# A change to a kernel

A Trainium2 kernel in raw Bass. Each change is traced through the code before it is run; then its result is given, and at the end why.

## The inputs

From the reference program:

~~~python
kernel_name = 'mk_flamingo_gated_d1_seqx_r4_e9f7d0'
~~~

The reference program's inputs, by name, type and shape:

~~~text
x: float32 [4, 512, 256]
ctx_1024: float32 [4, 512, 256]
mask_Bx1xSxS2_ik1: int32 [4, 1, 512, 512]
g_xattn: float32 [1]
g_ffn: float32 [1]
L0_xattn_adj: float32 [512, 512]
L0_xattn_Wq: float32 [256, 256]
L0_xattn_bq: float32 [256]
L0_xattn_Wk: float32 [256, 256]
L0_xattn_bk: float32 [256]
L0_xattn_Wv: float32 [256, 256]
L0_xattn_bv: float32 [256]
L0_xattn_Wo: float32 [256, 256]
L0_xattn_bo: float32 [256]
L0_ffn_gate_w: float32 [8, 256]
L0_ffn_w1: float32 [8, 256, 1024]
L0_ffn_b1: float32 [8, 1024]
L0_ffn_w2: float32 [8, 1024, 256]
L0_ffn_b2: float32 [8, 256]
~~~

## The kernel

This version passes the check below. Parts that the changes do not touch are left out, as marked.

~~~python
from contextlib import ExitStack
import concourse.bass as bass
from concourse import mybir
ALU = mybir.AluOpType
ACT = mybir.ActivationFunctionType
AX = mybir.AxisListType
F32 = mybir.dt.float32
BF16 = mybir.dt.bfloat16
I32 = mybir.dt.int32
ds = bass.ds
P = 128
EPS = 1e-5
SHUT = 1e28
BIG = 3e38
K_PARTS = (3, 3, 2)
PAIRS = sum(K_PARTS)
def build(nc, x, ctx_in, mask, g_xattn, g_ffn, adj, Wq, bq, Wk, bk, Wv, bv, Wo, bo,
          gate_w, w1, b1, w2, b2, out):
    B, S, E = x.shape
    X, _, DFF = w1.shape
    D = P // PAIRS
    H = E // D
    QT = S // P
    EC = E // P
    FC = DFF // P
    TOK = B * S
    NT = TOK // P
    SLOTS = NT + X - 1
    SLOTS_R = SLOTS + SLOTS % 2
    KNOWN = TOK - TOK // B
    EARLY = -(-(KNOWN - X * (P - 1)) // P)
    LATE = SLOTS - EARLY
    LATE_R = SLOTS_R - EARLY
    EROWS = 3
    EOUT = 4
    assert LATE % 2 == 0
    HG = 4
    NG = H // HG
    QH = 2
    GROUPS = QH * NG
    QPG = QT // QH
    TPG = QPG * HG
    TILES = GROUPS * TPG
    HALF = S // QH
    VW = 32
    NQ = P // (HG * D)
    assert (D, H, E, S) == (16, 16, 256, 512)
    NB = 6
    NS = 3
    NTB = 2
    LT = 4
    LE = 4
    LP = LE + 1
    LO = LP + QT
    LAG = LO + 1
    FIRST_ACT = (5, PAIRS, 0, 0)
    ACT_SHIFTS = (3, 6)
    def act_shifts(n):
        return n // 8 * len(ACT_SHIFTS) + sum(1 for i in range(n % 8) if i in ACT_SHIFTS)
    def pool_shifts(n):
        return n - act_shifts(n)
    def before(n, bufs):
        t = n % TILES
        if t >= bufs:
            return n - bufs
        if n < TILES:
            return None
        return n - t - 1 - (TILES - 1 - t) % bufs
    PRO = ["Wq", "Wk", "small", "next x", "next x", "next ctx", "next ctx", "next q", "next k", "next q", "next k",
           "Wv", "Wo", "gate"]
    PRE = len(PRO)
    FIRST_NEXT = PRO.index("next x")
    NEXT = 8
    TAIL_A = [(15, "heads", 0), (18, "heads", 1), (23, "turn", 0), (25, "turn", 1), (29, "out", 0),
              (33, "out", 1), (38, "normed", 0), (41, "normed", 1), (43, "gate", (0, 1)), (51, "rank", 0)]
    USES = sorted([(10, "values", 0), (11, "values", 1)] + TAIL_A
                  + [(12, "next x", 0), (14, "next x", 1), (17, "next ctx", 0), (19, "next ctx", 1),
                     (21, "next q", 0), (26, "next k", 0), (30, "next q", 1), (35, "next k", 1)]
                  + [(45, "heads", 2), (46, "heads", 3), (50, "turn", 2), (52, "turn", 3), (53, "out", 2),
                     (56, "out", 3), (61, "normed", 2), (63, "gate", (2,)), (64, "normed", 3),
                     (66, "gate", (3,))], key=lambda use: use[0])
    LAST_USES = sorted([(10, "values", 0), (11, "values", 1), (13, "heads", 0), (14, "heads", 1), (16, "turn", 0),
                        (18, "turn", 1), (20, "out", 0), (22, "out", 1), (27, "normed", 0), (29, "normed", 1),
                        (31, "gate", (0, 1)), (39, "rank", 0), (45, "heads", 2), (46, "heads", 3), (48, "turn", 2),
                        (50, "turn", 3), (52, "out", 2), (54, "out", 3), (59, "normed", 2), (61, "gate", (2,)),
                        (62, "normed", 3), (64, "gate", (3,))], key=lambda use: use[0])
    NEXT_USES = [(k, w, a) for k, w, a in USES if w.startswith("next")]
    ACT_AT, VE_AT, ACT_QK_AT, VE_QK_AT = 1, 1, 2, 3
    OUT_STATS_AT = VE_AT + 1
    OUT_RSTD = ({32: 0, 36: 1, 56: 2, 59: 3}, {23: 0, 25: 1, 55: 2, 57: 3})
    ROW_STEPS = ({36: 0, 39: 1, 59: 2, 63: 3}, {25: 0, 27: 1, 57: 2, 59: 3})
    SHIFT_STEP, EXP_STEP, PICK_STEPS = (45, 33), (46, 34), ((47, 48, 49), (35, 36, 37))
    STATS_STEPS, RSTD_STEP, NORM_STEPS = (61, 62, 64, 65), 66, (67, 69, 71, 73)
    CAST_STEPS = {n + VE_QK_AT + 1: (i, w, a) for i, (n, w, a) in enumerate(USES)
                  if w in ("next q", "next k")}
    SPLIT_STEPS = {n + 1: use for n, use in CAST_STEPS.items()}
    SLOT_STEPS, SCATTERED_STEP = ((53, 55, 57, 59), (41, 43, 45, 47)), (72, 60)
    TABLE_STEPS = (41, 42, 43, 44, 45, 48, 49, 50, 51, 52, 57, 58)
    INDEX_STEP = TILES - 2
    ABS_STEPS = {29: 0, 34: 1, 40: 2, 45: 3}
    SHUT_STEPS = {31: 0, 36: 1, 44: 2, 48: 3}
    MASK_STEPS, LATE_MASK_STEPS = {42: 0, 44: 1}, {13: 2, 15: 3}
    WV_STEP, WO_STEP, GATE_STEP, FIRST_NORM_STEPS = 2, 4, 6, (2, 3, 4, 5)
    assert min(USES)[0] >= LAG and max(USES)[0] + 3 < LAG + TILES
    PER = len(USES)
    LAST_SHIFT = len(LAST_USES) - PER
    assert PER % 2 == 0 and len(NEXT_USES) == NEXT
    def at_step(uses, n):
        return [(i, w, a) for i, (k, w, a) in enumerate(uses) if k == n]
    def ready(b, i):
        return b * PER + (PRE + i + 1)
    def free(b, i):
        return b * (PER // 2) + (PRE + i) // 2
    def first_next(j):
        return FIRST_NEXT + j - PRE
    def setup_at(what):
        return PRO.index(what) - PRE
    with ExitStack() as st:
        def sb(name, shape, dt=F32):
            return st.enter_context(nc.sbuf_tensor(name, shape, dt))
        def sem(name):
            return st.enter_context(nc.semaphore(name))
# ... lines 123 to 128 left out
        w1s = pt_flat.rearrange("p (u k f) -> p u k f", u=4, k=EC)
        prob = sb("prob", [P, NB, S])
        negmax = sb("negmax", [P, NB])
        vals = sb("vals", [P, QT, H, VW])
        o_sb = sb("o_sb", [P, NG, QH, HALF])
# ... lines 134 to 148 left out
        rstd = sb("rstd", [P, QT])
        early = prob[:].rearrange("p n s -> p (n s)")
        rowsm = early[0:X * FC, 3 * E:3 * E + P]
        rowsq = early[0:2 * EC, 4 * E:4 * E + P]
# ... lines 153 to 215 left out
        bank = [st.enter_context(nc.psum_tensor(f"bank{i}", [P, 512], F32)) for i in range(8)]
        sc_bank, tr_bank, pv_bank, sp_bank = bank[0:NS], bank[NS:NS + NTB], bank[5], bank[6:8]
        x1_d = nc.dram_tensor("x1_d", [TOK + 1, E], F32, kind="Internal").ap()
        xn_d = nc.dram_tensor("xn_d", [TOK + 1, E], F32, kind="Internal").ap()
        slot_d = nc.dram_tensor("slot_d", [X * TOK + P, 2], I32, kind="Internal").ap()
# ... lines 221 to 227 left out
        (s_small, s_gatew, s_bcast, s_x, s_ctx, s_mask, s_const, s_m, s_stat, s_mv, s_rstd,
         s_xn, s_p0, s_rest, s_p1, s_parts, s_stack, s_adjm, s_penal, s_v, s_score,
         s_xT, s_masked, s_shact, s_shpool, s_trans, s_cact, s_abs, s_pv, s_osb, s_tg, s_vinit) = [
            sem(n) for n in (
                "small", "gatew", "bcast", "x", "ctx", "mask", "const", "m", "stat", "mv",
# ... lines 233 to 260 left out
        def xg_bank(u):
            return bank[0][:, u * E:(u + 1) * E]
        def h_bank(u, c):
            return bank[1 + 2 * u + c // 4][:, (c % 4) * P:(c % 4 + 1) * P]
        def y_bank(u):
            return bank[5 + u][:, 0:E]
        def early_y_bank(s):
            return y_bank(0 if s == 1 else s % 2)
        block = st.enter_context(nc.Block())
        def wait_apart(eng, s, value):
            eng.wait_ge(s, value)
            eng.sem_inc(s_waited[eng is nc.vector], 1)
        FIRST = 16 * 2 * PAIRS
        STACKED = NQ * FIRST
        def place_of(h):
            m, near = divmod(h, H // EC)
            return near * EC + m
        def stack_in(eng, par, t, g, m0, m1, ranks, done):
            pairs = [(q, k) for q, n in enumerate(K_PARTS) for k in range(n)]
            for rank in ranks:
                a = pairs[rank][t]
                eng.dma_start(
                    stack[rank:P:PAIRS, par, t, g * HG * EC:(g + 1) * HG * EC].rearrange(
                        "p o (h m) s -> p (o h) m s", m=EC)[:, :, m0:m1].rearrange("p h m s -> p h (m s)"),
                    parts[g * (P // NQ):(g + 1) * (P // NQ), t, a, m0:m1].rearrange("p m s -> p (m s)")).then_inc(done, 16)
        def tile_of(n):
            g, r = divmod(n % TILES, TPG)
            qh, hg = divmod(g, NG)
            q2, j = divmod(r, HG)
            return g, qh * QPG + q2, q2, hg * HG + j, j
        @block.sync
        def _(sp):
            def load_w(n):
                sp.dma_start(wraw[:, n], (Wq, Wk, Wv, Wo)[n].rearrange("(m p) e -> p m e", p=P)
                             ).then_inc(s_wraw[n], 16)
# ... lines 296 to 321 left out
            def load_xres(t, u):
                sp.dma_start(xres[:, u], xt_v[ds(t, 1)].rearrange("b p e -> p (b e)")).then_inc(t_x[u], 16)
            def rows_out(b, t, k):
                u = k % 2
                sp.wait_ge(t_row, b * 4 + k + 1)
                sp.dma_start(x1_d[ds((t + u) * P, P), :], rows[:, u, 0:E]).then_inc(t_out[u], 16)
                sp.dma_start(xn_d[ds((t + u) * P, P), :], rows[:, u, E:2 * E]).then_inc(t_out[u], 16)
            def next_xres(b, nxt, k):
                sp.wait_ge(t_x1, b * 4 + k + 1)
                if nxt is not None:
                    load_xres(nxt + k % 2, k % 2)
            def rows_free(b, k):
                for u in range(2):
                    sp.wait_ge(t_out[u], b * 64 + (16 * k + 32))
                    sp.wait_ge(t_x2T, b * 4 + k + u + 1)
                    sp.sem_inc(t_rowfree, 1)
            def tail_pair(b, t, k, nxt):
                for u in range(2):
                    next_xres(b, nxt, k + u)
                for u in range(2):
                    rows_out(b, t, k + u)
                rows_free(b, k)
            def load_x(b):
                sp.wait_ge(s_xT, (b - 1) * 4 + 2)
                sp.dma_start(xin[:], x_v[ds(b, 1)].rearrange("b p t e -> p (b t) e")).then_inc(s_x, 16)
            def load_ctx(b):
                sp.wait_ge(s_xT, (b - 1) * 4 + 4)
                sp.dma_start(cin[:], c_v[ds(b, 1)].rearrange("b p t e -> p (b t) e")).then_inc(s_ctx, 16)
# ... lines 350 to 368 left out
            def load_w2(e):
                sp.dma_start(w2s[:, e], w2[e].rearrange("(c p) f -> p c f", p=P)).then_inc(r_w2, 16)
# ... lines 371 to 378 left out
            def early_w1(s):
                u = s % len(ew1)
                e = sp.value_load(eid[0:1, s:s + 1], min_val=0, max_val=X - 1)
                sp.dma_start(ew1[u], w1_v[ds(e, 1)].rearrange("x p k f -> p (x k) f")).then_inc(e_w1[u], 16)
# ... lines 383 to 404 left out
            rows_free(B, 0)
            def load_slots(j, v, after=None):
                at = sp.value_load(base_i[0:1, ds(j + EARLY, 1)], min_val=0, max_val=X * TOK)
                if after is not None:
                    sp.wait_ge(f_xt, after + EARLY)
                sp.dma_start(slots[:, ds(j + EARLY, 1), :].rearrange("p s a -> p (s a)"),
                             slot_d[ds(at, P), :]).then_inc(r_slots[v], 16)
            def load_w1(j, v, after=None):
                e = sp.value_load(eid[0:1, ds(j + EARLY, 1)], min_val=0, max_val=X - 1)
                if after is not None:
                    sp.wait_ge(f_h, FC * (after + EARLY))
                sp.dma_start(w1s[:, v], w1_v[ds(e, 1)].rearrange("x p k f -> p (x k) f")).then_inc(f_w1[v], 16)
# ... lines 417 to 431 left out
        def _(po):
# ... lines 433 to 440 left out
            def norm(b):
                wait_apart(po, s_mv, b * QT + QT)
                po.tensor_scalar(mv[:, :, 1], mv[:, :, 1], EPS, None, ALU.add).then_inc(s_eps, 1)
                po.wait_ge(s_eps, b + 1)
                po.tensor_tensor(rstd[:], mv[:, :, 1], minus_half[:], ALU.pow).then_inc(s_rstd, 1)
# ... lines 446 to 454 left out
            def numbers(dst, width, step, base):
                nonlocal n
                po.wait_ge(s_const, n)
                po.iota(iot[:, 0:width], pattern=[[step, width]], base=base,
                        channel_multiplier=0).then_inc(s_const, 1)
                po.wait_ge(s_const, n + 1)
                po.tensor_copy(dst, iot[:, 0:width]).then_inc(s_const, 1)
                n += 2
# ... lines 463 to 481 left out
            def mask(b, qt):
                wait_apart(po, s_penal, b * QT + qt + 1)
                po.tensor_tensor(adjm[:, qt], adjr[:, qt], maski[:, qt].bitcast(F32), ALU.subtract
                                 ).then_inc(s_adjm, 1)
            def cast(b, i, t, m):
                wait_apart(po, s_md[i % 2], free(b, i) + 1)
                po.tensor_copy(parts[:, t, 1, m], rest[:]).then_inc(s_p1, 1)
            def split(t, m, nxt):
                po.wait_ge(s_p1, nxt * 4 + (2 * m + t + 1))
                po.tensor_tensor(parts[:, t, 2, m], rest[:], parts[:, t, 1, m], ALU.subtract).then_inc(s_parts, 1)
# ... lines 492 to 495 left out
            def tail_rstd(b, k):
                u = k % 2
                wait_apart(po, t_mv, b * 4 + k + 1)
                po.tensor_scalar(mv2[:, u, 1:2], mv2[:, u, 1:2], EPS, None, ALU.add).then_inc(t_eps, 1)
                po.wait_ge(t_eps, b * 4 + k + 1)
                po.tensor_tensor(rstd2[:, u:u + 1], mv2[:, u, 1:2], minus_half[:, 0:1],
                                 ALU.pow).then_inc(t_rstd, 1)
            def pairs(b):
                po.tensor_copy(pair[:, :, 0], ids[:, ds(b, 1), :].rearrange("p b t -> p (b t)")).then_inc(r_ids, 1)
                po.wait_ge(r_ids, b + 1)
                po.wait_ge(r_wt, b + 1)
                wait_apart(po, r_pair, b + 1)
            def to_slots(t):
                po.indirect_dma_start(slot_d, bass.IndirectOffsetOnAxis(ap=posi[:, t:t + 1], axis=0),
                                      pair[:, t], None, bounds_check=X * TOK - 1,
                                      oob_is_err=False).then_inc(r_scat, 16)
            def slots_written(b):
                po.wait_ge(r_scat, b * (16 * QT) + 16 * QT)
                po.sem_inc(r_free, 1)
            def early_index():
                wait_apart(po, e_slots, 16 * EARLY)
                po.tensor_copy(eidx[:], slots[:, 0:EARLY, 0]).then_inc(e_idx, 1)
                wait_apart(po, e_idx, 1)
            def early_normed(s):
                if s >= EROWS:
                    wait_apart(po, f_xt, s - EROWS + 1)
                po.indirect_dma_start(erow[s % EROWS][1], None, xn_d,
                                      bass.IndirectOffsetOnAxis(ap=eidx[:, s:s + 1], axis=0)
                                      ).then_inc(e_row[s % EROWS], 16)
            def early_x(s):
                if s >= EROWS:
                    wait_apart(po, f_out, s - EROWS + 1)
                po.indirect_dma_start(erow[s % EROWS][0], None, x1_d,
                                      bass.IndirectOffsetOnAxis(ap=eidx[:, s:s + 1], axis=0)
                                      ).then_inc(e_x1[s % EROWS], 16)
            def early_scatter(s):
                wait_apart(po, f_out, s + 1)
                po.indirect_dma_start(out_v, bass.IndirectOffsetOnAxis(ap=eidx[:, s:s + 1], axis=0),
                                      eout[:, s % EOUT], None, bounds_check=TOK - 1,
                                      oob_is_err=False).then_inc(e_sc[s % EOUT], 16)
            def step(b, n, last=False):
                if (n < TILES or not last) and n % 8 not in ACT_SHIFTS:
                    m = n % TILES % NB
                    wait_apart(po, s_masked, b * TILES + n + 1)
                    po.tensor_scalar(prob[:, m], prob[:, m], -1.0, negmax[:, m:m + 1], ALU.mult, ALU.add
                                     ).then_inc(s_shpool, 1)
                if n in OUT_RSTD[last]:
# ... lines 543 to 595 left out
            def gather_normed(j, i, v):
                wait_apart(po, r_slots[v], i * 16 + 16)
                po.tensor_copy(gidx[:, v:v + 1], slots[:, ds(j + EARLY, 1), 0]).then_inc(f_gi, 1)
                wait_apart(po, f_gi, j + 1)
                po.indirect_dma_start(rows[:, v, E:2 * E], None, xn_d,
                                      bass.IndirectOffsetOnAxis(ap=gidx[:, v:v + 1], axis=0)
                                      ).then_inc(f_row[v], 16)
            def gather_x(j, i, v):
                po.tensor_copy(xidx[:, v:v + 1], slots[:, ds(j + EARLY, 1), 0]).then_inc(f_xi, 1)
                wait_apart(po, f_xi, j + 1)
                po.indirect_dma_start(rows[:, v, 0:E], None, x1_d,
                                      bass.IndirectOffsetOnAxis(ap=xidx[:, v:v + 1], axis=0)
                                      ).then_inc(f_x1[v], 16)
            def scatter_index(j, v):
                po.tensor_copy(sidx[:, v:v + 1], slots[:, ds(j + EARLY, 1), 0]).then_inc(f_si, 1)
            def scatter(j, v):
                wait_apart(po, f_si, j + 1)
                po.indirect_dma_start(out_v, bass.IndirectOffsetOnAxis(ap=sidx[:, v:v + 1], axis=0),
                                      orow[:, v], None, bounds_check=TOK - 1,
                                      oob_is_err=False).then_inc(f_sc[v], 16)
            def scattered(i, v):
                po.wait_ge(f_sc[v], i * 16 + 16)
                po.sem_inc(f_free, 1)
# ... lines 619 to 624 left out
            def hand_on(j, i, v, gi, first=False, more=True):
                if more:
                    wait_apart(po, f_xt, j + (EARLY + 1))
                    gather_normed(j + 2, gi, v)
                scatter_index(j, v)
                if not first:
                    scattered(i, 1 - v)
                wait_apart(po, f_out, j + (EARLY + 1))
                if more:
                    gather_x(j + 2, gi, v)
                scatter(j, v)
# ... lines 636 to 640 left out
            for j in range(LATE - 2, LATE):
                hand_on(j, (j - 1) // 2, j % 2, None, more=False)
        @block.tensor
        def _(pe):
            def bank_free(b, i):
                k = PRE + i
                if b > 0 or k >= 2:
                    pe.wait_ge(s_md[k % 2], free(b, i))
                return sp_bank[k % 2]
            pe.wait_ge(s_const, 3)
            def turn_w(w, i):
                pe.wait_ge(s_wraw[w], 16)
                o = bank_free(0, i)
                for k in range(EC):
                    for m in range(EC):
                        mm = pe.transpose(o[:, k * E + m * P:k * E + (m + 1) * P],
                                          wraw[:, w, m, k * P:(k + 1) * P], ident[:])
                mm.then_inc(s_m, 1)
            def keep_busy(n):
                for _ in range(n):
                    pe.matmul(bank[0][:, 0:2 * P], ones[:], ident[:].bitcast(BF16), start=True, stop=True)
# ... lines 662 to 671 left out
            def turn_in(b, i, src, k):
                o = bank_free(b, i)
                for t in range(QT):
                    mm = pe.transpose(o[:, t * P:(t + 1) * P], src[:, t, k * P:(k + 1) * P], ident[:])
                mm.then_inc(s_m, 1)
            def project(b, i, w, src, m, k):
                o = bank_free(b, i) if k == 0 else sp_bank[i % 2]
                mm = pe.matmul(o[:], wT[:, w, k, m * P:(m + 1) * P], src[:, k],
                               start=k == 0, stop=k == EC - 1)
                if k == EC - 1:
                    mm.then_inc(s_m, 1)
# ... lines 683 to 699 left out
            def next_rest(b, i, what, k):
                if what == "next q":
                    project(b, i, 0, xT, k, 1)
                if what == "next k":
                    project(b, i, 1, cT, k, 1)
            def values(b, i, h):
                o = bank_free(b, i)
                for t in range(2):
                    for k in range(EC):
                        mm = pe.matmul(o[:, t * E:(t + 1) * E], cT[:, k, (2 * h + t) * P:(2 * h + t + 1) * P],
                                       wT[:, 2, k], start=k == 0, stop=k == EC - 1)
                mm.then_inc(s_m, 1)
# ... lines 712 to 716 left out
                        pe.matmul(o[:, QT * X:(QT + 1) * X], ones[:], onehot[:, t], start=t == 0,
                                  stop=t == QT - 1)
                    pe.matmul(o[:, 0:QT * X], ltri[:], onehot[:].rearrange("p t x -> p (t x)"), start=True,
                              stop=False)
                    for t in range(QT - 1):
                        for t2 in range(t + 1, QT):
                            mm = pe.matmul(o[:, t2 * X:(t2 + 1) * X], ones[:], onehot[:, t], start=False,
                                           stop=t == QT - 2)
                    mm.then_inc(s_m, 1)
                    return
                if what == "gate":
                    pe.wait_ge(t_x2T, b * 4 + k[-1] + 1)
                    o = bank_free(b, i)
                    for j, kk in enumerate(k):
                        for c in range(EC):
                            mm = pe.matmul(o[:, j * X:(j + 1) * X], x2T[:, kk % 2, c], gateT[:, c],
                                           start=c == 0, stop=c == EC - 1)
                    mm.then_inc(s_m, 1)
                    return
                u = k % 2
                if what == "heads":
                    o = bank_free(b, i)
                    for a in range(NG):
                        mm = pe.transpose(o[:, a * P:(a + 1) * P], o_sb[:, a, int(k < 2), u * P:(u + 1) * P],
                                          ident[:])
                if what == "turn":
                    pe.wait_ge(t_attn, b * 4 + k + 1)
                    o = bank_free(b, i)
                    for c in range(EC):
                        mm = pe.transpose(o[:, c * P:(c + 1) * P], attn[:, u, c * P:(c + 1) * P], ident[:])
                if what == "out":
                    pe.wait_ge(t_atT, b * 4 + k + 1)
                    o = bank_free(b, i)
                    for c in range(EC):
                        mm = pe.matmul(o[:, 0:E], atT[:, u, c], wT[:, 3, c], start=c == 0, stop=c == EC - 1)
                if what == "normed":
                    pe.wait_ge(t_row, b * 4 + k + 1)
                    o = bank_free(b, i)
                    for c in range(EC):
                        mm = pe.transpose(o[:, c * P:(c + 1) * P], rows[:, u, E + c * P:E + (c + 1) * P],
                                          ident[:])
                mm.then_inc(s_m, 1)
            def scores(b, par, n):
                g, qt, q2, h, j = tile_of(n)
                m = n % TILES % NS
                if before(n, NS) is not None:
                    pe.wait_ge(s_masked, b * TILES + (before(n, NS) + 1))
                q = stack[:, par, 0, place_of(h), qt * P:(qt + 1) * P].rearrange("p o q -> p (o q)")
                k = stack[:, par, 1, place_of(h), :].rearrange("p o q -> p (o q)")
                pe.matmul(sc_bank[m][:], q, k, start=True, stop=True).then_inc(s_score, 1)
            def transposes(b, n):
                if n % 8 in ACT_SHIFTS:
                    pe.wait_ge(s_shact, b * act_shifts(TILES) + act_shifts(n + 1))
                else:
                    pe.wait_ge(s_shpool, b * pool_shifts(TILES) + pool_shifts(n + 1))
                if n >= NTB:
                    pe.wait_ge(s_cact, b * TILES + (n - NTB + 1))
                for c in range(QT):
                    mm = pe.transpose(tr_bank[n % NTB][:, c * P:(c + 1) * P], prob[:, n % TILES % NB, c * P:(c + 1) * P],
                                      ident[:])
                mm.then_inc(s_trans, 1)
            def weigh(b, g, c):
                if c == 0:
                    pe.wait_ge(s_cact, b * TILES + TPG * (g + 1))
                    pe.wait_ge(s_osb, b * GROUPS + (g + 2))
                hg = g % NG
                for j in range(HG):
                    mm = pe.matmul(pv_bank[32 * j:32 * j + 32, (g % 2) * HALF:(g % 2 + 1) * HALF],
                                   vals[:, c, hg * HG + j, :], pt[:, g % 2, c, j, :],
                                   start=c == 0, stop=c == QT - 1)
                if c == QT - 1:
                    mm.then_inc(s_pv, 1)
            def step(b, n, uses, last=False):
                if n < TILES or not last:
                    if n < NG * TPG and n % TPG == 0 and b == 0:
                        pe.wait_ge(s_first[n // TPG], FIRST)
                    if n == TILES:
                        pe.wait_ge(s_stack, b * STACKED + STACKED)
                    scores(b, ds((b + n // TILES) % 2, 1), n)
                if LT <= n and (n < TILES + LT or not last):
                    transposes(b, n - LT)
                if n >= LP + TPG and (n - LP) % TPG in (0, 2):
                    g, c = divmod(n - LP - TPG, TPG)
                    if g == 0 and c == 0:
                        pe.wait_ge(s_v, b * 2 + 2)
                    weigh(b, g, c)
                    weigh(b, g, c + 1)
                for i, what, k in at_step(uses, n - 1):
                    if what.startswith("next"):
                        next_rest(b, i, what, k)
                for i, what, k in at_step(uses, n):
                    if what == "heads" and k == 2:
                        pe.wait_ge(s_osb, b * GROUPS + (NG + 2))
                    if what == "values":
                        values(b, i, k)
                    elif what.startswith("next"):
                        next_use(b, i, what, k, b + 1)
                    else:
                        tail_use(b, i, what, k)
            keep_busy(8)
            for j, (n, what, k) in enumerate(NEXT_USES):
                next_use(0, first_next(j), what, k, 0)
                next_rest(0, first_next(j), what, k)
            pe.wait_ge(s_parts, 2)
            keep_busy(46)
            pe.wait_ge(t_ones, 2)
            for n in range(LAG):
                step(0, n, USES)
                if n == WV_STEP:
                    turn_w(2, setup_at("Wv"))
                if n == WO_STEP:
                    turn_w(3, setup_at("Wo"))
                if n == GATE_STEP:
                    pe.wait_ge(s_gatew, 16)
# ... lines 831 to 837 left out
            def early_turn(s):
                pe.wait_ge(e_row[s % EROWS], 16 * (s // EROWS + 1))
                for k in range(EC):
                    mm = pe.transpose(xg_bank(s % 2)[:, k * P:(k + 1) * P],
                                      erow[s % EROWS][1][:, k * P:(k + 1) * P], ident[:])
                mm.then_inc(f_xt, 1)
            def early_hidden(s, half):
                u = s % 2
                w = s % len(ew1)
                if half == 0:
                    pe.wait_ge(e_w1[w], 16 * (s // len(ew1) + 1))
                    pe.wait_ge(f_xgT, s + 1)
                for c in range(half * FC // 2, (half + 1) * FC // 2):
                    for k in range(EC):
                        mm = pe.matmul(h_bank(u, c), ew1[w][:, k, c * P:(c + 1) * P], xgT[:, u, k],
                                       start=k == 0, stop=k == EC - 1)
                    mm.then_inc(f_h, 1)
            def early_y(s, half):
                u = s % 2
                e = pe.value_load(eid[0:1, s:s + 1], min_val=0, max_val=X - 1)
                if half == 0:
                    pe.wait_ge(f_tmp, s + (2 if s in (1, 2) else 1))
                    pe.wait_ge(r_w2, 16 * X)
                for c in range(half * FC // 2, (half + 1) * FC // 2):
                    pe.wait_ge(f_hT, s * FC + c + 1)
                    w = w2s[:, ds(e, 1), c, :].rearrange("p x e -> p (x e)")
                    mm = pe.matmul(early_y_bank(s), hT[:, u, c], w, start=c == 0, stop=c == FC - 1)
                if half == 1:
                    mm.then_inc(f_y, 1)
            def last_tail(what, k=0):
                i = next(i for i, (n, w, a) in enumerate(TAIL_A) if w == what and (what == "gate" or a == k))
                tail_use(B, i + LAST_SHIFT, what, TAIL_A[i][2])
# ... lines 870 to 907 left out
            def turn_rows(i, v):
                pe.wait_ge(f_row[v], i * 16 + 16)
                for k in range(EC):
                    mm = pe.transpose(xg_bank((v + EARLY) % 2)[:, k * P:(k + 1) * P], rows[:, v, E + k * P:E + (k + 1) * P],
                                      ident[:])
                mm.then_inc(f_xt, 1)
            def expert(j, i, v, last=False):
# ... lines 915 to 918 left out
                for c in range(FC):
# ... lines 920 to 922 left out
                    mm.then_inc(f_h, 1)
                if not last:
                    turn_rows(i + v, 1 - v)
                pe.wait_ge(f_tmp, j + (EARLY + 1))
# ... lines 927 to 941 left out
        def _(act):
            def turned_w(w, i):
                act.wait_ge(s_m, ready(0, i))
                act.activation(wT[:, w], sp_bank[i % 2][:].rearrange("p (k f) -> p k f", k=EC), ACT.Copy,
                               ).then_inc(s_md[i % 2], 1)
            def turned_heads(w, i):
                act.wait_ge(s_m, ready(0, i))
                act.activation(wT[:, w].rearrange("p k (g d h) -> p (k g) h d", g=E // (HG * D), d=D),
                               sp_bank[i % 2][:].rearrange("p (g h d) -> p g h d", h=HG, d=D), ACT.Copy,
                               scale=float(D) ** -0.5 if w == 0 else 1.0).then_inc(s_md[i % 2], 1)
            turned_heads(0, setup_at("Wq"))
            act.wait_ge(s_small, 48)
            act.activation(rowsp.rearrange("c g d h -> c g h d"), rowsq.rearrange("c (g h d) -> c g h d", h=HG, d=D),
                           ACT.Copy).then_inc(s_perm, 1)
            turned_heads(1, setup_at("Wk"))
            small = setup_at("small")
            act.wait_ge(s_m, ready(0, small))
            act.activation(colsm[:], sp_bank[small % 2][:, 0:X * FC + 2 * EC], ACT.Copy).then_inc(s_tg, 1)
            act.wait_ge(s_tg, 1)
            act.activation(bqc, bqc, ACT.Copy, scale=float(D) ** -0.5).then_inc(s_md[small % 2], 1)
            act.wait_ge(s_md[small % 2], free(0, small) + 1)
            def next_use(b, i, what, k, nxt):
                o = sp_bank[i % 2]
                act.wait_ge(s_m, ready(b, i))
                if what in ("next x", "next ctx"):
                    dst = xT if what == "next x" else cT
                    act.activation(dst[:, k], o[:], ACT.Copy).then_inc(s_xT, 1)
                    act.wait_ge(s_xT, nxt * 4 + (1 if what == "next x" else 3) + k)
                    act.sem_inc(s_md[i % 2], 1)
                else:
                    t = int(what == "next k")
                    if nxt == 1:
                        for g in range(NG):
                            act.wait_ge(s_first[g], FIRST)
                    if nxt > 1:
                        act.wait_ge(s_stack, (nxt - 1) * STACKED)
                    act.activation(parts[:, t, 0, k], o[:], ACT.Identity,
                                   bias=(bqc, bkc)[t][:, k:k + 1]).then_inc(s_p0, 1)
            def tail_use(b, i, what, k):
                if what not in ("turn", "normed"):
                    return
                act.wait_ge(s_m, ready(b, i))
                dst, done = (atT, t_atT) if what == "turn" else (x2T, t_x2T)
                act.activation(dst[:, k % 2], sp_bank[i % 2][:, 0:E].rearrange("p (k q) -> p k q", k=EC),
                               ACT.Copy).then_inc(done, 1)
                act.wait_ge(done, b * 4 + k + 1)
                act.sem_inc(s_md[i % 2], 1)
            def route_exp(b):
                act.wait_ge(r_sub, b + 1)
                act.activation(logit[:], logit[:], ACT.Exp).then_inc(r_exp, 1)
            def take_abs(b, qt):
                if qt == 0:
                    act.wait_ge(s_mask, b * 16 + 16)
                act.activation(maski[:, qt].bitcast(F32), maski[:, qt], ACT.Abs).then_inc(s_abs, 1)
            def shut_out(b, qt):
                act.wait_ge(s_abs, b * QT + qt + 1)
                act.activation(maski[:, qt].bitcast(F32), maski[:, qt].bitcast(F32), ACT.Relu, scale=-SHUT,
                               bias=shut[:]).then_inc(s_penal, 1)
            def step(b, n, uses, last=False):
                c = n - LE
                if 0 <= c and (c < TILES or not last):
                    g, qt, q2, h, j = tile_of(c)
                    act.wait_ge(s_trans, b * TILES + c + 1)
                    if c >= 2 * TPG:
                        act.wait_ge(s_pv, b * GROUPS + (c // TPG - 1))
                    act.activation(pt[:, g % 2, :, j, q2 * P:(q2 + 1) * P],
                                   tr_bank[c % NTB][:].rearrange("p (c q) -> p c q", c=QT),
                                   ACT.Exp).then_inc(s_cact, 1)
                if n >= LO + TPG and (n - LO) % TPG == 0:
                    g = (n - LO) // TPG - 1
                    act.wait_ge(s_pv, b * GROUPS + g + 1)
                    act.activation(o_sb[:, g % NG, g // NG], pv_bank[:, (g % 2) * HALF:(g % 2 + 1) * HALF],
                                   ACT.Copy).then_inc(s_osb, 1)
                if n in ABS_STEPS and not last:
                    take_abs(b + 1, ABS_STEPS[n])
                if n in SHUT_STEPS and not last:
                    shut_out(b + 1, SHUT_STEPS[n])
                for i, what, k in at_step(uses, n - ACT_AT):
                    if what in ("next x", "next ctx"):
                        next_use(b, i, what, k, b + 1)
                    elif not what.startswith("next"):
                        tail_use(b, i, what, k)
                for i, what, k in at_step(uses, n - ACT_QK_AT):
                    if what in ("next q", "next k"):
                        next_use(b, i, what, k, b + 1)
                if n == EXP_STEP[last]:
                    route_exp(b)
                if (n < TILES or not last) and n % 8 in ACT_SHIFTS:
                    m = n % TILES % NB
                    act.wait_ge(s_masked, b * TILES + n + 1)
                    act.activation(prob[:, m], prob[:, m], ACT.Identity, scale=-1.0,
                                   bias=negmax[:, m:m + 1]).then_inc(s_shact, 1)
            act.wait_ge(s_half, 2)
            for j, (n, what, k) in enumerate(NEXT_USES):
                next_use(0, first_next(j), what, k, 0)
                if (what, k) == ("next ctx", 1):
                    take_abs(0, 0)
                    shut_out(0, 0)
                if (what, k) == ("next k", 0):
                    take_abs(0, 1)
                    shut_out(0, 1)
                if (what, k) == ("next q", 1):
                    act.wait_ge(s_parts, 2)
                    stack_in(act, ds(0, 1), 1, 0, 0, 1, range(FIRST_ACT[0]), s_first[0])
            stack_in(act, ds(0, 1), 1, 1, 0, 1, range(FIRST_ACT[1]), s_first[1])
            for qt in range(QT // 2, QT):
                take_abs(0, qt)
                shut_out(0, qt)
            for n in range(LAG):
                step(0, n, USES)
                if n == WV_STEP:
                    turned_w(2, setup_at("Wv"))
                if n == WO_STEP:
                    turned_w(3, setup_at("Wo"))
                if n == GATE_STEP:
                    gate = setup_at("gate")
                    act.wait_ge(s_m, ready(0, gate))
                    act.activation(gateT[:].rearrange("p k x -> p (k x)"), sp_bank[gate % 2][:, 0:EC * X],
                                   ACT.Copy).then_inc(s_md[gate % 2], 1)
                    act.wait_ge(s_bcast, 64)
                    act.activation(tg[:], gr[:], ACT.Tanh).then_inc(s_tg, 1)
            for b in range(B - 1):
                for n in range(LAG, LAG + TILES):
                    step(b, n, USES)
            def turned_rows(s, u):
                act.wait_ge(f_xt, s + 1)
                act.activation(xgT[:, u], xg_bank(u).rearrange("p (k q) -> p k q", k=EC),
                               ACT.Copy).then_inc(f_xgT, 1)
            def hidden(s, u, e, half):
                act.wait_ge(f_h, s * FC + (half + 1) * (FC // 2))
                for c in range(half * FC // 2, (half + 1) * FC // 2):
                    act.activation(hT[:, u, c], h_bank(u, c), ACT.Relu, bias=b1c[:, ds(e * FC + c, 1)]
                                   ).then_inc(f_hT, 1)
            def expert_of(s):
                return act.value_load(eid[0:1, ds(s, 1)], min_val=0, max_val=X - 1)
            def last_tail(what, k):
                i = next(i for i, (n, w, a) in enumerate(TAIL_A) if w == what and a == k)
                tail_use(B, i + LAST_SHIFT, what, k)
# ... lines 1080 to 1109 left out
            def expert(j, v, last=False):
                u = (v + EARLY) % 2
                e = act.value_load(eid[0:1, ds(j + EARLY, 1)], min_val=0, max_val=X - 1)
                for half in range(2):
                    hidden(j + EARLY, u, e, half)
                if not last:
                    turned_rows(j + (EARLY + 1), 1 - u)
            act.wait_ge(r_eid, 1)
# ... lines 1118 to 1124 left out
        def _(ve):
            def norm_stats(b, t):
                ve.wait_ge(s_x, b * 16 + 16)
                ve.bn_stats(stats[:, t], xin[:, t]).then_inc(s_stat, 1)
                wait_apart(ve, s_stat, b * QT + t + 1)
                ve.bn_aggr(mv[:, t], stats[:, t]).then_inc(s_mv, 1)
            def norm(b, t):
                ve.wait_ge(s_rstd, b + 1)
                ve.tensor_scalar(xin[:, t], xin[:, t], mv[:, t, 0:1], rstd[:, t:t + 1],
                                 ALU.subtract, ALU.mult).then_inc(s_xn, 1)
            def next_use(b, i, what, m, nxt):
                if what not in ("next q", "next k"):
                    return
                t = int(what == "next k")
                k = 2 * m + t + 1
                ve.wait_ge(s_p0, nxt * 4 + k)
                if nxt > 0 or k > 1:
                    ve.wait_ge(s_parts, nxt * 4 + (k - 1))
                ve.scalar_tensor_tensor(out=rest[:], in0=sp_bank[i % 2][:], scalar=(bqc, bkc)[t][:, m:m + 1],
                                        in1=parts[:, t, 0, m], op0=ALU.add, op1=ALU.subtract
                                        ).then_inc(s_md[i % 2], 1)
            def values(b, i, h):
                ve.wait_ge(s_m, ready(b, i))
                for t in range(2):
                    ins = ve.tensor_tensor(vals[:, 2 * h + t, :, 0:D],
                                           sp_bank[i % 2][:, t * E:(t + 1) * E].rearrange("p (h d) -> p h d", d=D),
                                           bvb[:].rearrange("p (h d) -> p h d", d=D), ALU.add)
                    ins.then_inc((s_rest, s_v)[t], 1)
                ve.wait_ge(s_v, b * 2 + h + 1)
                ve.wait_ge(s_rest, b * 2 + h + 1)
                ve.sem_inc(s_md[i % 2], 1)
# ... lines 1156 to 1186 left out
            def row_stats(b, k):
                u = k % 2
                ve.wait_ge(t_x1, b * 4 + k + 1)
                ve.bn_stats(st2[:, u], rows[:, u, 0:E]).then_inc(t_stat, 1)
                wait_apart(ve, t_stat, b * 4 + k + 1)
                ve.bn_aggr(mv2[:, u], st2[:, u]).then_inc(t_mv, 1)
            def norm_row(b, k):
                u = k % 2
                r = rows[:, u]
                ve.wait_ge(t_rstd, b * 4 + k + 1)
                ve.tensor_scalar(r[:, E:2 * E], r[:, 0:E], mv2[:, u, 0:1], rstd2[:, u:u + 1],
                                 ALU.subtract, ALU.mult).then_inc(t_row, 1)
            def per_tile(ap):
                return ap.rearrange("p (t o) -> p t o", o=1).to_broadcast([P, QT, X])
            def per_expert(ap):
                return ap.rearrange("p (o x) -> p o x", o=1).to_broadcast([P, QT, X])
            ROUTE_LINKS = 9
            class Links:
                k = 0
            def link(ins, b):
                Links.k += 1
                ins.then_inc(r_dve, 1)
                ve.wait_ge(r_dve, b * ROUTE_LINKS + Links.k)
            def route_shift(b, i):
                ve.wait_ge(s_md[i % 2], free(b, i) + 1)
                Links.k = 0
                link(ve.tensor_reduce(mx[:], logit[:], AX.X, ALU.max), b)
                ve.tensor_tensor(logit[:], logit[:], per_tile(mx[:]), ALU.subtract).then_inc(r_sub, 1)
            def route_tops(b):
                ve.wait_ge(r_free, b + 1)
                ve.wait_ge(r_exp, b + 1)
                link(ve.tensor_reduce(sm[:], logit[:], AX.X, ALU.add), b)
                link(ve.tensor_reduce(em[:], logit[:], AX.X, ALU.max), b)
                link(ve.tensor_tensor(key[:], logit[:], per_tile(em[:]), ALU.is_equal), b)
            def route_first(b):
                link(ve.tensor_tensor(key[:], key[:], per_expert(seven[:]), ALU.mult), b)
                link(ve.tensor_reduce(km[:], key[:], AX.X, ALU.max), b)
                ve.scalar_tensor_tensor(out=onehot[:], in0=key[:], scalar=live[:, ds(b, 1)], in1=per_tile(km[:]),
                                        op0=ALU.mult, op1=ALU.is_equal).then_inc(r_oh, 1)
            def route_weight(b):
                link(ve.reciprocal(wt[:], sm[:]), b)
                link(ve.tensor_tensor(wt[:], wt[:], em[:], ALU.mult), b)
                ve.tensor_scalar(pair[:].bitcast(F32)[:, :, 1], wt[:], tg[:, 1:2], None, ALU.mult).then_inc(r_wt, 1)
            def place_tokens(b, i, o):
                ve.tensor_tensor(place[:], o[:, 0:QT * X].rearrange("p (t x) -> p t x", x=X),
                                 per_expert(region[:]), ALU.add).then_inc(r_mx, 1)
                ve.wait_ge(r_mx, b + 1)
                ve.tensor_tensor(region[:], region[:], o[:, QT * X:(QT + 1) * X], ALU.add).then_inc(s_md[i % 2], 1)
                ve.tensor_tensor(place[:], place[:], onehot[:], ALU.mult).then_inc(r_st, 1)
                ve.wait_ge(r_st, b + 1)
                link(ve.tensor_reduce(posf[:], place[:], AX.X, ALU.add), b)
                assert Links.k == ROUTE_LINKS
                ve.tensor_scalar(posi[:], posf[:], dead[:, ds(b, 1)], None, ALU.add).then_inc(r_pair, 1)
            class Early:
                k = 0
            def early(ins):
                Early.k += 1
                ins.then_inc(e_dve, 1)
                ve.wait_ge(e_dve, Early.k)
            def per_slot(ap):
                return ap.rearrange("p (s o) -> p s o", o=1).to_broadcast([P, EARLY, X])
            def per_slot_expert(ap):
                return ap.rearrange("p (o x) -> p o x", o=1).to_broadcast([P, EARLY, X])
            def early_count():
                early(ve.tensor_tensor(cnt[:], region[:], region0[:], ALU.subtract))
                early(ve.tensor_tensor(cmp_t[:, :, 1:NT], cnt[:].rearrange("p (x o) -> p x o", o=1).to_broadcast([P, X, NT - 1]),
                                       thr[:, 1:NT].rearrange("p (o t) -> p o t", o=1).to_broadcast([P, X, NT - 1]),
                                       ALU.is_ge))
            def early_tiles():
                early(ve.tensor_reduce(tiles[:], cmp_t[:, :, 1:NT], AX.X, ALU.add))
                early(ve.tensor_scalar(span[:], tiles[:], -float(P), float(TOK), ALU.mult, ALU.add))
            def early_sum(src, dst, n):
                early(ve.tensor_copy(dst[:, 0:n], src[:, 0:n]))
                early(ve.tensor_tensor(dst[:, n:], src[:, n:], src[:, 0:X - n], ALU.add))
            def early_expert_of():
                early(ve.tensor_tensor(cmp_s[:, 0:EARLY], per_slot(slotn[:, 0:EARLY]), per_slot_expert(end[:]), ALU.is_ge))
                early(ve.tensor_reduce(ef[:, 0:EARLY], cmp_s[:, 0:EARLY], AX.X, ALU.add))
            def early_expert_id():
                early(ve.tensor_scalar(eid[:, 0:EARLY], ef[:, 0:EARLY], float(X - 1), None, ALU.min))
                early(ve.tensor_tensor(cmp_s[:, 0:EARLY], cmp_s[:, 0:EARLY], per_slot_expert(span[:]), ALU.mult))
            def early_base():
                early(ve.tensor_reduce(bf[:, 0:EARLY], cmp_s[:, 0:EARLY], AX.X, ALU.add))
                early(ve.scalar_tensor_tensor(out=bf[:, 0:EARLY], in0=slotn[:, 0:EARLY], scalar=float(P), in1=bf[:, 0:EARLY],
                                              op0=ALU.mult, op1=ALU.add))
                ve.tensor_scalar(base_i[:, 0:EARLY], bf[:, 0:EARLY], float(X * TOK), None, ALU.min).then_inc(e_eid, 1)
            def early_least():
                early(ve.tensor_scalar(least[:], end[:], float(EARLY), None, ALU.min))
                early(ve.tensor_copy(done[:, 0:1], least[:, 0:1]))
            def early_done():
                early(ve.tensor_tensor(done[:, 1:], least[:, 1:], least[:, 0:X - 1], ALU.subtract))
                early(ve.tensor_tensor(stepd[:, 0:X - 1], done[:, 1:], done[:, 0:X - 1], ALU.subtract))
            def early_last():
                early(ve.tensor_scalar(stepd[:, X - 1:], done[:, X - 1:], -1.0, None, ALU.mult))
                early(ve.tensor_scalar(least[:, 0:1], done[:, 0:1], float(P), None, ALU.mult))
            def early_span():
                early(ve.tensor_scalar(stepd[:], stepd[:], float(P), float(TOK), ALU.mult, ALU.add))
            gate_i = next(i for i, (n, w, k) in enumerate(USES) if w == "gate")
            last_gate_i = next(i for i, (n, w, k) in enumerate(LAST_USES) if w == "gate")
            def step(b, n, uses, last=False):
                if n < TILES or not last:
                    g, qt, q2, h, j = tile_of(n)
                    m = n % TILES
                    if n % (TILES // 2) == 0:
                        ve.wait_ge(s_adjm, b * QT + (n // (TILES // 2) + 1) * (QT // 2))
                    if before(n, NB) is not None:
                        ve.wait_ge(s_trans, b * TILES + (before(n, NB) + 1))
                    wait_apart(ve, s_score, b * TILES + n + 1)
                    ve.tensor_tensor_reduce(out=prob[:, m % NB], in0=sc_bank[m % NS][:], in1=adjm[:, qt],
                                            scale=-1.0, scalar=BIG, op0=ALU.add, op1=ALU.min,
                                            accum_out=negmax[:, m % NB:m % NB + 1]).then_inc(s_masked, 1)
                for i, what, k in at_step(uses, n - VE_AT):
                    if what == "values":
                        values(b, i, k)
                    elif not what.startswith("next"):
                        tail_use(b, i, what, k)
                for i, what, k in at_step(uses, n - VE_QK_AT):
# ... lines 1303 to 1316 left out
                if last:
# ... lines 1318 to 1339 left out
                    if n == TABLE_STEPS[11]:
                        early_span()
                if not last and b + 2 < B:
                    if n in STATS_STEPS:
                        norm_stats(b + 2, STATS_STEPS.index(n))
# ... lines 1345 to 1384 left out
            def expert_out(s, e, y, x, o, w):
                ve.tensor_tensor(o, y, b2b[:, ds(e, 1), :].rearrange("p x e -> p (x e)"), ALU.add).then_inc(f_tmp, 1)
                ve.wait_ge(f_tmp, s + 3)
                ve.scalar_tensor_tensor(out=o, in0=o, scalar=w, in1=x, op0=ALU.mult, op1=ALU.add).then_inc(f_out, 1)
            def early_out(s):
                e = ve.value_load(eid[0:1, s:s + 1], min_val=0, max_val=X - 1)
                ve.wait_ge(f_y, s + 1)
                ve.wait_ge(e_x1[s % EROWS], 16 * (s // EROWS + 1))
                if s >= EOUT:
                    ve.wait_ge(e_sc[s % EOUT], 16 * (s // EOUT))
                expert_out(s, e, early_y_bank(s), erow[s % EROWS][0], eout[:, s % EOUT],
                           slots[:, s].bitcast(F32)[:, 1:2])
            def last_tail(what, k=0):
                i = next(i for i, (n, w, a) in enumerate(TAIL_A) if w == what and (what == "gate" or a == k))
                tail_use(B, i + LAST_SHIFT, what, TAIL_A[i][2])
                return i + LAST_SHIFT
# ... lines 1401 to 1417 left out
            def then(ins):
                nonlocal linked
                linked += 1
                ins.then_inc(r_dve, 1)
                ve.wait_ge(r_dve, linked)
# ... lines 1423 to 1431 left out
            while step < X:
                then(ve.tensor_copy(dst[:, 0:step], src[:, 0:step]))
                then(ve.tensor_tensor(dst[:, step:], src[:, step:], src[:, 0:X - step], ALU.add))
                src, dst = dst, end2 if dst is end else end
                step *= 2
            cmp_l, slot_l, ef_l, bf_l = cmp_s[:, 0:LATE_R], slotn[:, 0:LATE_R], ef[:, 0:LATE_R], bf[:, 0:LATE_R]
            then(ve.tensor_tensor(cmp_l, slot_l.rearrange("p (s o) -> p s o", o=1).to_broadcast([P, LATE_R, X]),
                                  src[:].rearrange("p (o x) -> p o x", o=1).to_broadcast([P, LATE_R, X]), ALU.is_ge))
            then(ve.tensor_reduce(ef_l, cmp_l, AX.X, ALU.add))
            then(ve.tensor_scalar(eid[:, EARLY:], ef_l, float(X - 1), None, ALU.min))
            then(ve.tensor_tensor(cmp_l, cmp_l,
                                  span[:].rearrange("p (o x) -> p o x", o=1).to_broadcast([P, LATE_R, X]), ALU.mult))
# ... lines 1444 to 1448 left out
            def expert(j, i, v):
                e = ve.value_load(eid[0:1, ds(j + EARLY, 1)], min_val=0, max_val=X - 1)
                ve.wait_ge(f_y, j + (EARLY + 1))
                ve.wait_ge(f_x1[v], i * 16 + 16)
                ve.tensor_tensor(ytmp[:, v], y_bank((v + EARLY) % 2),
                                 b2b[:, ds(e, 1), :].rearrange("p x e -> p (x e)"), ALU.add).then_inc(f_tmp, 1)
                ve.wait_ge(f_tmp, j + (EARLY + 3))
                ve.wait_ge(f_free, j + 1)
                ve.scalar_tensor_tensor(out=orow[:, v], in0=ytmp[:, v],
                                        scalar=slots[:].bitcast(F32)[:, ds(j + EARLY, 1), 1], in1=rows[:, v, 0:E],
                                        op0=ALU.mult, op1=ALU.add).then_inc(f_out, 1)
# ... lines 1460 to 1465 left out
_INS = ["x", "ctx_1024", "mask_Bx1xSxS2_ik1", "g_xattn", "g_ffn", "L0_xattn_adj", "L0_xattn_Wq",
        "L0_xattn_bq", "L0_xattn_Wk", "L0_xattn_bk", "L0_xattn_Wv", "L0_xattn_bv", "L0_xattn_Wo",
        "L0_xattn_bo", "L0_ffn_gate_w", "L0_ffn_w1", "L0_ffn_b1", "L0_ffn_w2", "L0_ffn_b2"]
def kernel(**inputs):
# ... lines 1470 to 1474 left out
    for name in _INS:
        a = np.ascontiguousarray(inputs[name])
        arrays[f"in_{name}"] = a
        args.append(nc.dram_tensor(f"in_{name}", a.shape, mybir.dt.from_np(a.dtype), kind="ExternalInput").ap())
    shape = inputs["x"].shape
    out = nc.dram_tensor("out_y", shape, F32, kind="ExternalOutput").ap()
# ... lines 1481 to 1484 left out
~~~

## The check

Each version is built for the chip and then run in the instruction-level simulator with its race detector on. The run must end, and the outputs must be finite and agree with the reference within bounds. A version can fail by a data race, a semaphore race, a deadlock, NaN or inf, wrong values, a read of memory that it has not written, or a refusal by the build. The simulator fills memory that was never written with NaN and refuses most reads of bytes that still belong to an earlier tile.

## Change 1, to the kernel above

~~~diff
--- before.py
+++ after.py
@@ -46,8 +46,8 @@
     NQ = P // (HG * D)
     assert (D, H, E, S) == (16, 16, 256, 512)
     NB = 6
-    NS = 3
-    NTB = 2
+    NS = 2
+    NTB = 3
     LT = 4
     LE = 4
     LP = LE + 1
~~~

### Trace

1. The diff has one hunk with two constants. `NS` goes from 3 to 2, so `sc_bank = bank[0:NS]` becomes banks 0-1. `NTB` goes from 2 to 3, so `tr_bank = bank[NS:NS + NTB]` becomes banks 2-4. `pv_bank` stays `bank[5]` and `sp_bank` stays `bank[6:8]`. Semaphores touched through the wait values: `s_masked` in `scores`, and `s_cact` in `transposes`. Indices touched: `% NS` and `% NTB`.

2. Sizes. S = 512 gives QT = 4; QH = 2 gives QPG = 2; H = 16 and HG = 4 give NG = 4. So GROUPS = 8, TPG = 8, TILES = 64. LT = 4, LE = 4, LP = 5, LO = 9, LAG = 10. Eight banks are still in use and each tile is [128, 512] fp32, one 2 KiB bank. Space is unchanged.

3. Score banks. `scores` uses `m = n % TILES % NS` and waits for `before(n, NS) + 1`. Trips: n = 0 and 1 have no wait. n = 2 waits `s_masked >= 1`. n = 40 waits for tile 38, same bank 0. At n = 64, t = 0, `before` gives 64 - 0 - 1 - 63 % 2 = 62, bank 0. At n = 65 it gives 65 - 1 - 1 - 62 % 2 = 63, bank 1. The vector engine reads `sc_bank[m % NS]` with m = n % 64. The helper `before` closes the score side for a depth of two.

4. Could two score banks deadlock? Scores n needs masked n-2, which needs `s_trans` for tile n-8 through NB = 6. Transpose n-8 was issued at step n-4, ahead of scores n on the tensor queue. No cycle there.

5. Transpose banks within one batch. The writer is `tr_bank[n % NTB]`, the reader `tr_bank[c % NTB]`, and the guard `pe.wait_ge(s_cact, b * TILES + (n - NTB + 1))`. For b = 0, n = 3: wait 1, so tile 0 has been read, bank index 0. For n = 40: wait 38, tile 37 read, and 40 % 3 = 37 % 3 = 1. Closed in mid-batch.

6. Does the batch boundary hold? Unlike `prob` and `sc_bank`, the index has no `% TILES`. The scalar engine shows `for n in range(LAG, LAG + TILES)`, n = 10..73, so c runs 6..69 for each b; the tensor engine's transposes use n - LT, the same 6..69. Its main loop is left out, but its `step` and semaphore offsets `b * TILES` follow the same numbering. The old 64 % 2 = 0 made c = 69 (index 1) and the next c = 6 (index 0) alternate. Now 64 % 3 = 1.

7. Run the boundary. Batch 0, c = 69: global tile 69, index 69 % 3 = 0, bank 2. Batch 1, c = 6: global tile 70, index 0, bank 2 again. The guard for it is `s_cact >= 64 + (6 - 3 + 1) = 68`, which says tiles 0..67 were read. Tile 69, the bank's present content, may be unread.

8. Does another wait order it? Tile 70 has 6 % 8 = 6, in `ACT_SHIFTS`, so the tensor engine waits on `s_shact`. The scalar engine issues that shift at step n = 70 of batch 0, after the Exp of c = 66 only; it proves tile 66, not 69. `scores` at n = 10 waits `s_masked` for global tile 72, whose `prob` slot needs only `s_trans` of tile 66. `weigh` at n = 69 waits `s_cact` 64. At n = 73 there is no use (the last is at 66), and n = 10's "values" use is traced after the transposes. Nothing printed waits for `s_cact` 70.

9. The tensor engine therefore may write bank 2 while the scalar Exp of tile 69 still reads it or has not begun. The Trainium skill's PSUM page says that two engines on one bank and quadrant at once are not arbitrated but collide; semaphores must keep them apart. The other wraps hold: c = 7 replaces tile 67 under wait 69, and c = 8 replaces tile 68 under wait 70.

10. Expert phase: `h_bank` covers banks 1-4, so bank 2 now follows transposes rather than scores there. The loops deciding the handover are left out; no finding is taken from them. `LAST_USES` stops at `n < TILES + LT`, c = 63.

11. Weighing: the boundary needs B >= 2, which `range(B - 1)` and the next-batch pipeline imply. The unordered write of tile 70 over tile 69 exists on every schedule, and the race detector should meet it at the first batch change, before any wrong sums are compared. Forecast: a data race in PSUM bank 2.

Verdict before the run: it fails with a data race (chance of passing: 4 in 100).

### Result

The version failed with a data race.

~~~text
PsumBankConflict: PSUM bank conflict (core 0): Activation READ(bank2) and the earlier PE WRITE(bank2) both use PSUM bank 2, partitions 0-31, and nothing orders them: the earlier instruction is PE instruction #707 and engine Activation is only synchronized with PE instructions through #702.
Prior Instruction I-2967 :  PE Matmult out=[dt.float32@bank2_set+384:[[512, 128], [1, 128]]] in=[dt.float32@ident_set:[[128, 128], [1, 128]], dt.float32@prob_set+384:[[3072, 128], [1, 128]]] start_tensor_calc=True stop_tensor_calc=True is_transpose=True tile_size=(128, 128) tile_position=(0, 0)  update:S[trans]++1
Current Instruction I-6714 : ACT Activation wait:S[pv]>=7 out=[dt.float32@pt_set+384:[[8192, 128], [1024, 4], [1, 128]]] in=[dt.float32@bank2_set:[[512, 128], [1, 512]], 0, 1, 0] func=ActivationFunctionType.Exp  update:S[cact]++1
~~~

## Trying a fix

Step 7 found this fault. The Activation read of bank 2, with `S[pv]>=7` and `pt_set+384`, is the Exp of tile 69; the PE write from `prob_set+384`, slot 0, is the transpose of tile 70. The bank number and its guard must both wrap at `TILES`, as in `scores`.

~~~diff
--- before.py
+++ after.py
@@ -770,8 +770,8 @@
                 else:
                     pe.wait_ge(s_shpool, b * pool_shifts(TILES) + pool_shifts(n + 1))
-                if n >= NTB:
-                    pe.wait_ge(s_cact, b * TILES + (n - NTB + 1))
+                if before(n, NTB) is not None:
+                    pe.wait_ge(s_cact, b * TILES + (before(n, NTB) + 1))
                 for c in range(QT):
-                    mm = pe.transpose(tr_bank[n % NTB][:, c * P:(c + 1) * P], prob[:, n % TILES % NB, c * P:(c + 1) * P],
+                    mm = pe.transpose(tr_bank[n % TILES % NTB][:, c * P:(c + 1) * P], prob[:, n % TILES % NB, c * P:(c + 1) * P],
                                       ident[:])
                 mm.then_inc(s_trans, 1)
@@ -1006,5 +1006,5 @@
                         act.wait_ge(s_pv, b * GROUPS + (c // TPG - 1))
                     act.activation(pt[:, g % 2, :, j, q2 * P:(q2 + 1) * P],
-                                   tr_bank[c % NTB][:].rearrange("p (c q) -> p c q", c=QT),
+                                   tr_bank[c % TILES % NTB][:].rearrange("p (c q) -> p c q", c=QT),
                                    ACT.Exp).then_inc(s_cact, 1)
                 if n >= LO + TPG and (n - LO) % TPG == 0:
~~~

Tile 69 now uses index 2 and tile 70 index 0, whose earlier tile 67 is covered by the wait for 68. At the wrap, tiles 64, 65 and 66 wait for tiles 63, 61 and 62. Tile 64 waits for the tile just before it, but the Exp of 63 needs nothing from a later tensor step, so no deadlock follows. The left-out handover of bank 2 to the expert phase remains a small risk; the last `weigh` already waits for every tile. Chance of passing: 89 in 100.

The patched version passed the check.

The run confirms that the two hunks together pass in the simulator, the left-out handover included; the patched version was not run on a chip. The patch cures the fault. At the wrap, tile 64 now waits for the Exp of tile 63, because both use index 0. "Must both wrap at `TILES`" is too strong: indexing both sides by `(b * TILES + n) % NTB` under the old guard would also match bank and wait.

## Why change 1 failed

The slot arithmetic of the code decides the case: a wait that counts global tiles protects a bank only if the tile that last used that bank is among those counted. Before the change 64 % 2 = 0 kept the index in step across the batches, and tile 70 replaced tile 68 under wait 69. A chip is harmed too: the Trainium skill's PSUM page says collisions are not arbitrated, and tile 69 can be overwritten before it is read.

The trace in hindsight. The forecast was right. Step 7 decided it, and step 8 rightly found no other wait that orders the pair.

False: step 8's "Nothing printed waits for `s_cact` 70"; the transposes of c = 8 wait for 64 + 6 = 70, as step 9 itself says, though too late to guard c = 6. Step 10's "`LAST_USES` stops at `n < TILES + LT`": that condition stands in the tensor engine's `step`; `LAST_USES` ends at 64.

Step 6 took the tensor engine's order over batches from an unprinted loop; the message supports it. Step 10's "banks 1-4" needs an `FC` above 4; here it is 1024 // 128 = 8. Its open handover to the expert phase is settled in the simulator by the patched version, which has the same bank split.

To carry over. When a ring's depth changes and its index comes from a tile number that steps back at each batch, while its wait counts tiles over all batches, recompute for the first slots after every step back and every wrap which tile last used the bank, and check that the wait proves it read. If the new depth divides the tiles per batch, the old formulas still agree. If it does not, the index and the wait may have to be changed together.
